# A change to a kernel

A Trainium2 kernel in raw Bass for eight cores. Each change is traced through the code before it is run; then its result is given, and at the end why.

## The inputs

From the reference program:

~~~python
kernel_name = 'mk_seq_postln_d1_jaxref_2048_fbcebd'
def setup_inputs(seed: int = 0):
    np.random.seed(seed)
    _w = jnp.asarray
    def _L0_attn_setup():
        import jax, jax.numpy as jnp
        import numpy as np
        D_MODEL = 2048
        N_HEADS = 16
        HEAD_DIM = D_MODEL // N_HEADS
        NEG_BIG = -1e+30
        key = jax.random.key(seed)
        ks = jax.random.split(key, 9)
        B, T = (2, 2048)
        s_in = 1.0 / np.sqrt(D_MODEL)
        s_hd = 1.0 / np.sqrt(D_MODEL)
        return {'q_input': jax.random.normal(ks[0], (B, T, D_MODEL), dtype=jnp.float32), 'Wq': jax.random.normal(ks[1], (D_MODEL, D_MODEL), dtype=jnp.float32) * s_in, 'bq': jnp.zeros((D_MODEL,), dtype=jnp.float32), 'Wk': jax.random.normal(ks[2], (HEAD_DIM, D_MODEL), dtype=jnp.float32) * s_in, 'bk': jnp.zeros((HEAD_DIM,), dtype=jnp.float32), 'Wv': jax.random.normal(ks[3], (HEAD_DIM, D_MODEL), dtype=jnp.float32) * s_in, 'bv': jnp.zeros((HEAD_DIM,), dtype=jnp.float32), 'Wo': jax.random.normal(ks[4], (D_MODEL, D_MODEL), dtype=jnp.float32) * s_hd, 'bo': jnp.zeros((D_MODEL,), dtype=jnp.float32)}
    _L0_attn_in = _L0_attn_setup()
    def _L0_ffn_setup():
        import jax, jax.numpy as jnp
        import numpy as np
        B, S, D, H = (4, 2048, 2048, 8192)
        def fwht(x):
            orig_shape = x.shape
            n = orig_shape[-1]
            x = x.reshape(-1, n)
            h = 1
            while h < n:
                xb = x.reshape(-1, n // (2 * h), 2, h)
                a = xb[:, :, 0, :]
                b = xb[:, :, 1, :]
                x = jnp.stack([a + b, a - b], axis=2).reshape(-1, n)
                h *= 2
            scale = jnp.asarray(1.0 / np.sqrt(n), dtype=x.dtype)
            return (x * scale).reshape(orig_shape)
        key = jax.random.key(seed)
        kx, k1, k2, k3 = jax.random.split(key, 4)
        x = jax.random.normal(kx, (B, S, D), dtype=jnp.float32)
        W1 = jax.random.normal(k1, (H, D), dtype=jnp.float32) * (1.0 / np.sqrt(D))
        W2 = jax.random.normal(k2, (D, H), dtype=jnp.float32) * (1.0 / np.sqrt(H))
        W3 = jax.random.normal(k3, (H, D), dtype=jnp.float32) * (1.0 / np.sqrt(D))
        return {'x': x, 'W1': W1, 'W2': W2, 'W3': W3}
    _L0_ffn_in = _L0_ffn_setup()
    _d = {
        "L0_attn_q_input": _L0_attn_in["q_input"],
        "L0_attn_Wq": _L0_attn_in["Wq"],
        "L0_attn_bq": _L0_attn_in["bq"],
        "L0_attn_Wk": _L0_attn_in["Wk"],
        "L0_attn_bk": _L0_attn_in["bk"],
        "L0_attn_Wv": _L0_attn_in["Wv"],
        "L0_attn_bv": _L0_attn_in["bv"],
        "L0_attn_Wo": _L0_attn_in["Wo"],
        "L0_attn_bo": _L0_attn_in["bo"],
        "L0_ffn_W1": _L0_ffn_in["W1"],
        "L0_ffn_W2": _L0_ffn_in["W2"],
        "L0_ffn_W3": _L0_ffn_in["W3"],
    }
    _x0 = _d["L0_attn_q_input"]
    _d["L0_attn_q_input"] = jax.random.normal(jax.random.fold_in(jax.random.key(seed), 1), (2, 4096, 2048), dtype=_x0.dtype)
    del _x0
    return _d
~~~

## The kernel

This version passes the check below. Parts that the changes do not touch are left out, as marked.

~~~python
import contextlib
import numpy as np
import ml_dtypes
import concourse.bass as bass
import concourse.mybir as mybir
from concourse.alu_op_type import AluOpType as ALU
from concourse.bass_utils import run_bass_kernel_spmd
F32 = mybir.dt.float32
BF16 = mybir.dt.bfloat16
U8 = mybir.dt.uint8
AF = mybir.ActivationFunctionType
AX = mybir.AxisListType
B, T, D, HN, HD, HF = 2, 4096, 2048, 16, 128, 8192
DC = D // 128
J = 8
NG = 4
SC = float(1.0 / np.sqrt(128.0))
FW = float(1.0 / np.sqrt(8192.0))
EPS_LN = 1.0e-5
def build_program():
    nc = bass.Bass("TRN2", target_bir_lowering=False)
    XBT = nc.dram_tensor("XBT", [D, T], BF16, kind="ExternalInput")
    XW = nc.dram_tensor("XW", [128, DC * 1536], BF16, kind="ExternalInput")
    XOWN = nc.dram_tensor("XOWN", [1024, D], F32, kind="ExternalInput")
    WQH = nc.dram_tensor("WQH", [12, 128, DC * 128], BF16, kind="ExternalInput")
    WKS = nc.dram_tensor("WKS", [128, DC * 128], BF16, kind="ExternalInput")
    WVS = nc.dram_tensor("WVS", [128, DC * 128], BF16, kind="ExternalInput")
    WOS = nc.dram_tensor("WOS", [4, 128, 16 * 512], BF16, kind="ExternalInput")
    W1S = nc.dram_tensor("W1S", [64, 128, DC * 128], BF16, kind="ExternalInput")
    W3S = nc.dram_tensor("W3S", [64, 128, DC * 128], BF16, kind="ExternalInput")
    W2S = nc.dram_tensor("W2S", [4, 32, 128, 1024], BF16, kind="ExternalInput")
    BQC = nc.dram_tensor("BQC", [128, 16], F32, kind="ExternalInput")
    BKC = nc.dram_tensor("BKC", [128, 1], F32, kind="ExternalInput")
    BVR = nc.dram_tensor("BVR", [128, 128], F32, kind="ExternalInput")
    BOR = nc.dram_tensor("BOR", [128, D], F32, kind="ExternalInput")
    CONSTI = nc.dram_tensor("CONSTI", [128, 256], BF16, kind="ExternalInput")
    MASKI = nc.dram_tensor("MASKI", [128, 128], BF16, kind="ExternalInput")
    EPSI = nc.dram_tensor("EPSI", [128, 2], F32, kind="ExternalInput")
    OUT = nc.dram_tensor("OUT", [J, 128, D], F32, kind="ExternalOutput")
    X1D = nc.dram_tensor("X1D", [J, 128, D], F32)
    stack = contextlib.ExitStack()
    with stack:
        ent = stack.enter_context
        def sem(name):
            return ent(nc.semaphore(name))
        GA = ent(nc.sbuf_tensor("GA", [128, 209920], U8))
        CB = ent(nc.sbuf_tensor("CB", [128, 256], BF16))
        BQ = ent(nc.sbuf_tensor("BQ", [128, 16], F32))
        BK = ent(nc.sbuf_tensor("BK", [128, 1], F32))
        BVB = ent(nc.sbuf_tensor("BVB", [128, 128], F32))
        RS = ent(nc.sbuf_tensor("RS", [128, 16], F32))
        LNS = ent(nc.sbuf_tensor("LNS", [128, 256], F32))
        EPSB = ent(nc.sbuf_tensor("EPSB", [128, 2], F32))
        PS = ent(nc.psum_tensor("PS", [128, 4096], F32))
        pb = [PS[:, i * 512:i * 512 + 512] for i in range(8)]
        dCB = sem("dCB")
        dMask = sem("dMask")
# ... lines 58 to 63 left out
        dWV = sem("dWV")
        dXW = [sem("dXW%d" % i) for i in range(16)]
        dWQH = [sem("dWQH%d" % i) for i in range(6)]
        dXTB = [sem("dXTB%d" % i) for i in range(3)]
        dR = [sem("dR%d" % i) for i in range(8)]
        dWO = [sem("dWO%d" % i) for i in range(4)]
        dAT = [sem("dAT%d" % i) for i in range(2)]
        dX1T = sem("dX1T")
        dW1 = [sem("dW1%d" % i) for i in range(3)]
        dW3 = [sem("dW3%d" % i) for i in range(3)]
        dX1W = sem("dX1W")
        dX1R = sem("dX1R")
        dW2 = [sem("dW2%d" % i) for i in range(16)]
        dOUT = [sem("dOUT%d" % i) for i in range(8)]
        dOUTR = [sem("dOUTR%d" % i) for i in range(4)]
        tK = sem("tK")
        tV = sem("tV")
        tQ = sem("tQ")
        tQK = sem("tQK")
        tAV = sem("tAV")
        tAT = sem("tAT")
        tO = sem("tO")
        tG = sem("tG")
        tL = sem("tL")
        tH = sem("tH")
        tW2 = sem("tW2")
        tDend = sem("tDend")
        vQ = sem("vQ")
        vV = sem("vV")
        vInit = sem("vInit")
        vSum = sem("vSum")
        vRec = sem("vRec")
        vAN = sem("vAN")
        vAT = sem("vAT")
        vO = sem("vO")
        vBN = sem("vBN")
        vAggr = sem("vAggr")
        vNM = sem("vNM")
        vHM = sem("vHM")
        vX1 = sem("vX1")
        vBf = sem("vBf")
        vLast = sem("vLast")
        vD = sem("vD")
        vBN2 = sem("vBN2")
        vAggr2 = sem("vAggr2")
        vNB2 = sem("vNB2")
        vNM2 = sem("vNM2")
        sK = sem("sK")
        sQ = sem("sQ")
        sE = sem("sE")
        sLn = sem("sLn")
        sRs = sem("sRs")
        sSil = sem("sSil")
        sHid = sem("sHid")
        sLn2 = sem("sLn2")
        sRs2 = sem("sRs2")
        sNM2 = sem("sNM2")
        pMask = sem("pMask")
        pBO = sem("pBO")
        block = ent(nc.Block())
        GB = GA.bitcast(BF16)
        GF = GA.bitcast(F32)
        def vb(off, n):
            return GB[:, off // 2: off // 2 + n]
        def vf(off, n):
            return GF[:, off // 4: off // 4 + n]
        O_R = 0
        O_WO = 65536
        O_B = 131072
        O_C = 163840
        O_KT = 163840
        O_VP = 172032
        O_MASK = 180736
        O_PB = 181248
        O_AN = 191488
        O_BO = 197632
        O_XTM = 205824
        O_XTB = 0
        O_WK = 49152
        O_WQ = 57344
        O_XW = 81920
        R = vf(O_R, J * D)
        kT = vb(O_KT, 4096)
        VW = 136
        vP = vb(O_VP, 32 * VW)
        vP3 = vP.rearrange("p (s x) -> p s x", x=VW)
        maskP = vb(O_MASK, 128)
        NP = 10
        pbuf = [vb(O_PB + i * 1024, 512) for i in range(NP)]
        attn = [vb(O_AN + i * 1024, 512) for i in range(2)]
        bo = vf(O_BO, 2048)
        x1tm = vb(O_XTM, 2048)
        q5 = vb(O_B, DC * 1024).rearrange("p (k g x h) -> p k g x h", k=J, g=NG, h=4)
        q4r = vb(O_B, DC * 1024).rearrange("p (k g x) -> p k g x", k=J, g=NG)
        x1T4 = vb(O_B, DC * 1024).rearrange("p (k c x) -> p k c x", k=J, c=DC)
# ... lines 159 to 163 left out
        xw3 = vb(O_XW, DC * 1536).rearrange("p (c x) -> p c x", c=DC)
        w1b = [vb(O_C + i * 4096, 2048) for i in range(3)]
        w3b = [vb(O_C + 12288 + i * 4096, 2048) for i in range(3)]
        O_SIL = O_C + 24576
# ... lines 168 to 171 left out
        O_SPARE = O_SIL + 14336
        O_W2 = O_SIL + 16384
        NW2 = 16
        w2b = [vb(o, 1024) for o in
               [O_W2, O_W2 + 2048]
               + [O_C + sl * 4096 + o for sl in (1, 2, 0) for o in (0, 2048, 12288, 14336)]
               + [O_SIL, O_SIL + 2048]]
        O_HID = [(O_WO, O_R), (O_WO + 32768, O_R + 32768)]
        def hid_off(t, th):
            return O_HID[th][t // 32] + t % 32 * 1024
        def sum_off(i, th):
            return O_HID[th][0] + i * 2048
        def diff_off(i, th):
            if i > 0:
                return O_HID[th][1] + (i - 1) * 2048
            return O_SPARE if th == 0 else O_HID[0][1] + 15 * 2048
        def out_tile(m_at, th):
            i, r = m_at // 4, m_at % 4
            return (sum_off(i, th) if r < 2 else diff_off(i, th)) + r % 2 * 1024
        O_X1 = [O_B + k * 8192 for k in range(4)] + [O_WO + k * 8192 for k in range(4)]
        x1 = [vf(o, 2048) for o in O_X1]
        IDN = CB[:, 0:128]
        H128 = CB[:, 128:256]
        NU = J * NG
        def n_exp(k, g):
            return NG * 4 * (k * (k + 1) // 2) + g * 4 * (k + 1)
        tiles = [(k, g, it) for k in range(J) for g in range(NG) for it in range(4 * (k + 1))]
        NT = len(tiles)
        def score_bank(n):
            return (0, 1, 7)[n % 3]
        def p_tile(n):
            return pbuf[n % NP]
        def quarter_of(k, it):
            return max(0, it - 4 * k)
        def n_diag(k, g, it):
            return 4 * (k * NG + g) + it - 4 * k + 1
        def av_bank(u):
            return 2 + 2 * (u % 2)
        NL = 12
# ... lines 211 to 214 left out
        def use_of(n):
            t, th = units[n]
            return t if t < 64 - NL or th == 0 else t + NL
        def last_unit(use):
            return max(n for n in range(128) if use_of(n) == use)
        def g_bank(n):
            return (2, 4, 0, 6)[n % 4]
        LAG = 3
        UT = 2 * NG
        def turn_at(u):
            return 3 if u < NG else 5
        def kv_at(blk, v, i):
            t = 1 + 7 * (blk - 6) + 3 * v
            return t + (3 * i // 64 if v else 3 * i // 16)
        def o_from(k):
            return 26 + 78 * k
        def o_at(k, i):
            if k < J - 2:
                return o_from(k) + 70 * i // 64 + 2 * (i // 16)
            return o_from(k) + 74 * i // 32 + 2 * (i // 16) if i < 32 else NT
        def o_bank(k, oc):
            if k < J - 2:
                return 6
            return (6, 6, 6, 0)[oc] if k == J - 2 else (1, 7, 6, 0)[oc]
        def rstd_at(k):
            return o_from(k) + 78
        def norm_at(k):
            return o_from(k) + 80
        def bo_at(nn):
            k, g, it = tiles[nn]
            if k == 1 and it in (1, 2):
                return 2 * g + it - 1
            if k in (3, 4) and it in (1, 3, 5, 7) and 4 * (k - 3) + g < 6:
                return 8 + 4 * (4 * (k - 3) + g) + it // 2
            return None
        def q_bank(h):
            return 2 * h if h < 4 else 2 * (h % 2)
        def k_bank(blk):
            return 6 if blk >= 6 else 4 + 2 * (blk % 2)
        def v_bank(blk):
            return 6 if blk >= 6 else 5 + 2 * (blk % 2)
        def row_stats(k):
            return LNS[:, k * 32:k * 32 + 32]
        def d_bank(ps_, tt):
            return (0, 1, 6, 7)[tt] if ps_ % 2 else 2 + tt
        def heads(t):
            return t.rearrange("p (h x) -> p h x", h=4)
        def tensor(e):
            def mm(out, lhsT, rhs, start, stop, tp=None):
                if tp is None:
                    return e.matmul(out, lhsT, rhs, start=start, stop=stop,
                                    skip_group_check=True)
                return e.matmul(out, lhsT, rhs, start=start, stop=stop,
                                skip_group_check=True, tile_position=tp)
            def q_mm(h, c, w):
                for th in range(2):
                    m = mm(pb[q_bank(h) + th][:], w, xw3[:, c, th * 512:th * 512 + 512],
                           c == 0, c == DC - 1)
                if c == DC - 1:
                    m.then_inc(tQ, 1)
            def q_head(h):
                e.wait_ge(dWQH[(h - 4) % 6], 16 * ((h - 4) // 6 + 1))
                e.wait_ge(sQ, h - 3 if h < 6 else h - 1)
                e.wait_ge(vQ, h - 3 if h < 6 else h - 1)
                for c in range(DC):
                    q_mm(h, c, wqh[(h - 4) % 6][:, c * 128:c * 128 + 128])
            def k_mm(blk, c):
                m = mm(pb[k_bank(blk)][:], wkB[:, c * 128:c * 128 + 128],
                       xtb[blk % 3][:, c * 512:c * 512 + 512], c == 0, c == DC - 1)
                if c == DC - 1:
                    m.then_inc(tK, 1)
            def v_mm(blk, i):
                kt, c = i // 16, i % 16
                m = mm(pb[v_bank(blk)][:, kt * 128:kt * 128 + 128],
                       xtb[blk % 3][:, c * 512 + kt * 128:c * 512 + kt * 128 + 128],
                       wvB[:, c * 128:c * 128 + 128], c == 0, c == DC - 1)
                if i == 63:
                    m.then_inc(tV, 1)
            def kv_block(blk):
                if blk == 0:
# ... lines 295 to 297 left out
                    e.wait_ge(vQ, 4)
                elif blk >= 2:
                    e.wait_ge(sK, blk - 1)
                    e.wait_ge(vV, blk - 1)
                e.wait_ge(dXTB[blk % 3], 16 * (blk // 3 + 1))
                for c in range(DC):
                    k_mm(blk, c)
                for i in range(64):
                    v_mm(blk, i)
            for c in range(DC):
                e.wait_ge(dXW[c], 16)
                for h in range(4):
                    q_mm(h, c, xw3[:, c, 1024 + h * 128:1024 + h * 128 + 128])
            for h in (4, 5, 6):
                q_head(h)
            for blk in range(4):
                kv_block(blk)
                q_head(7 + blk)
            q_head(11)
            kv_block(4)
            for h in (12, 13, 14, 15):
                q_head(h)
            kv_block(5)
            def turn(u):
                e.wait_ge(vAN, u + 1)
                for j in range(4):
                    m = mm(pb[av_bank(u)][:, j * 128:j * 128 + 128],
                           attn[u % 2][:, j * 128:j * 128 + 128], IDN, True, True)
                m.then_inc(tAT, 1)
            def av(k, g, it):
                u = k * NG + g
                nn = n_exp(k, g) + it
                if it == 0 and u >= 2:
                    e.wait_ge(vAT if u - 2 < UT else vAN, u - 1)
                if it == 0 and g == 0:
                    e.wait_ge(vV, k + 1)
                q0 = quarter_of(k, it)
                if it < 4 * k:
                    e.wait_ge(sE, nn + 1)
                else:
                    e.wait_ge(pMask, n_diag(k, g, it))
                for j in range(q0, 4):
                    o = av_bank(u) * 512 + j * 256
                    m = mm(PS[:, o:o + 129], p_tile(nn)[:, j * 128:j * 128 + 128],
                           vP3[:, it, 0:129], it == 0 and j % 2 == 0, it == 4 * k + j)
                m.then_inc(tAV, 1)
            def o_mm(k, i):
# ... lines 345 to 389 left out
            for k in range(J):
                for g in range(NG):
                    u = k * NG + g
                    for it in range(4 * (k + 1)):
# ... lines 394 to 401 left out
                        mm(pb[score_bank(nn)][:, c0:512], kT[:, it * 128:it * 128 + 128],
                           q4r[:, k, g, c0:512], True, True).then_inc(tQK, 1)
                        if nn >= LAG:
                            av(*tiles[nn - LAG])
                        if 0 < u <= UT and it == turn_at(u):
                            turn(u - 1)
                        beside(nn)
# ... lines 409 to 413 left out
            def chain(n, w, bank):
                th = units[n][1]
                for c in range(DC):
                    m = mm(pb[bank][:], w[:, c * 128:c * 128 + 128],
                           x1T4[:, 4 * th:4 * th + 4, c, :], c == 0, c == DC - 1)
                return m
            def h128(n):
                e.wait_ge(vHM, n + 1)
                mm(pb[g_bank(n)][:], H128, hbuf[n % 2], True, True).then_inc(tH, 1)
            for n in range(128):
                if n == 0:
                    e.wait_ge(dX1T, 64)
                elif n == 2:
                    e.wait_ge(dX1T, 128)
                    e.wait_ge(vO, 32)
                elif n >= 4:
                    e.wait_ge(sHid, n - 3)
                w = use_of(n)
                e.wait_ge(dW1[w % 3], 16 * (w // 3 + 1))
                chain(n, w1b[w % 3], g_bank(n)).then_inc(tG, 1)
                if n > 0:
                    h128(n - 1)
                if n >= 4:
                    e.wait_ge(vHM, n - 3)
                e.wait_ge(dW3[w % 3], 16 * (w // 3 + 1))
                chain(n, w3b[w % 3], g_bank(n) + 1).then_inc(tL, 1)
            def down(ps_, i, tt):
                th, pair = ps_ // 4, 32 * ps_ + i // 2
                if ps_ % 4 == 0 and tt == 0 and i % 4 == 0:
                    e.wait_ge(vLast, 16 * th + i // 4 + 1)
                e.wait_ge(dW2[pair % NW2], 16 * (pair // NW2 + 1))
                if i == 0 and ps_ > 1:
                    e.wait_ge(vD, 4 * (ps_ - 2) + tt + 1)
                d = mm(pb[d_bank(ps_, tt)][:], vb(out_tile(i, th) + tt * 256, 128),
                       w2b[pair % NW2][:, i % 2 * 512:i % 2 * 512 + 512], i == 0, i == 63)
                if tt == 3 and i % 2 == 1:
                    d.then_inc(tW2, 1)
                elif i == 63:
                    d.then_inc(tDend, 1)
            e.wait_ge(sHid, 126)
            e.wait_ge(vHM, 126)
            for ps_ in range(8):
                last = 16 if ps_ == 7 else 4
                if ps_ == 1:
                    e.wait_ge(sHid, 128)
                for i in range(64 - last):
                    for tt in range(4):
                        down(ps_, i, tt)
                    if ps_ == 0 and i == 1:
                        h128(127)
                for tt in range(4):
                    for i in range(64 - last, 64):
                        down(ps_, i, tt)
        def vector(e):
            e.memset(vP3[:, :, 128:129], 1.0).then_inc(vInit, 1)
            def q_out(h):
                e.wait_ge(tQ, h + 1)
                e.tensor_scalar_add(q5[:, 4:8, h // 4, :, h % 4], heads(pb[q_bank(h) + 1]),
                                    BQ[:, h:h + 1]).then_inc(vQ, 1)
            def v_out(blk):
                e.wait_ge(tV, blk + 1)
                e.tensor_add(vP3[:, 4 * blk:4 * blk + 4, 0:128], heads(pb[v_bank(blk)]),
                             BVB[:].unsqueeze(1).to_broadcast([128, 4, 128])).then_inc(vV, 1)
            e.wait_ge(dBQ, 16)
# ... lines 478 to 488 left out
            def divide(u):
                ps = PS[:, av_bank(u) * 512:av_bank(u) * 512 + 1024].rearrange("p (h x) -> p h x", h=4)
                rs = RS[:, (u % 2) * 8:(u % 2) * 8 + 4]
                rec = RS[:, (u % 2) * 8 + 4:(u % 2) * 8 + 8]
                e.wait_ge(tAV, n_exp(*divmod(u + 1, NG)))
                e.tensor_scalar_add(rs, ps[:, :, 128], 1e-30).then_inc(vSum, 1)
                e.wait_ge(vSum, u + 1)
                e.reciprocal(rec, rs).then_inc(vRec, 1)
                e.wait_ge(vRec, u + 1)
                if 2 <= u < UT + 2:
                    e.wait_ge(tAT, u - 1)
                elif u >= UT + 2:
                    e.wait_ge(dAT[u % 2], 16 * ((u - UT) // 2))
                e.tensor_mul(heads(attn[u % 2]), ps[:, :, 0:128],
                             rec.unsqueeze(2).to_broadcast([128, 4, 128])).then_inc(vAN, 1)
            def turned(u):
                k, g = u // NG, u % NG
                e.wait_ge(tAT, u + 1)
                e.tensor_copy(q4r[:, k, g, :], pb[av_bank(u)][:]).then_inc(vAT, 1)
            def o_out(k, oc):
                r = R[:, k * 2048 + oc * 512:k * 2048 + oc * 512 + 512]
                st = row_stats(k)
                e.wait_ge(pBO, 4 * k + oc + 1)
                e.wait_ge(tO, 4 * k + oc + 1)
                e.tensor_add(r, pb[o_bank(k, oc)][:], r).then_inc(vO, 1)
                e.wait_ge(vO, 4 * k + oc + 1)
                e.bn_stats(st[:, oc * 6:oc * 6 + 6], r).then_inc(vBN, 1)
                if oc == 3:
                    e.wait_ge(vBN, 4 * k + 4)
                    e.bn_aggr(st[:, 24:26], st[:, 0:24]).then_inc(vAggr, 1)
            def norm(k):
                st = row_stats(k)
                e.wait_ge(sRs, k + 1)
                e.wait_ge(dX1T, 16 * k)
                e.tensor_scalar(x1tm, R[:, k * 2048:k * 2048 + 2048], st[:, 24:25], st[:, 27:28],
                                op0=ALU.subtract, op1=ALU.mult).then_inc(vNM, 1)
            def beside(nn):
                for blk in (6, 7):
                    if kv_at(blk, 1, 63) == nn:
                        v_out(blk)
                for k in range(J - 1):
                    for oc in range(4):
                        if o_at(k, 16 * oc + 15) == nn:
                            o_out(k, oc)
                    if k < J - 2 and norm_at(k) == nn:
                        norm(k)
# ... lines 535 to 551 left out
            def residual(k):
                st = row_stats(k)
                r = R[:, k * 2048:k * 2048 + 2048]
                e.wait_ge(vNM, k + 1)
                e.tensor_scalar(r, r, st[:, 24:25], st[:, 27:28],
                                op0=ALU.subtract, op1=ALU.mult).then_inc(vX1, 1)
            done = 0
            def eight(i, th, q):
# ... lines 560 to 562 left out
                X = bfX.rearrange("p (t x) -> p t x", t=8)
                Xp = bfX.rearrange("p (a b x) -> p a b x", a=2, b=2)
                Yp = bfY.rearrange("p (a b x) -> p a b x", a=2, b=2)
                Y = bfY.rearrange("p (t x) -> p t x", t=8)
# ... lines 567 to 579 left out
            def four(h, j, th):
                nonlocal done
                v = vb(O_HID[th][h], 16384).rearrange("p (a j x) -> p a j x", a=4, j=8)[:, :, j, :]
                X = bfX.rearrange("p (a x) -> p a x", a=4)
                for q in range(2):
# ... lines 585 to 591 left out
                    done += 4
            def two(i, th):
                nonlocal done
                a = vb(sum_off(i, th), 1024)
                b = vb(O_HID[th][1] + i * 2048, 1024)
                e.wait_ge(vBf, done)
                if 16 * th + i > 0:
                    e.wait_ge(vLast, 16 * th + i)
                e.tensor_sub(vb(diff_off(i, th), 1024), a, b).then_inc(vBf, 1)
                e.tensor_add(a, a, b).then_inc(vLast, 1)
                done += 1
            def transform(n):
                i, r = n // 16 - 1, n % 16
                if 0 <= i < 6 and r < 8:
                    eight(i, r // 4, r % 4)
                elif 108 <= n < 112:
                    eight(6, 0, n - 108)
                elif 72 <= n < 80:
                    four(0, n - 72, 0)
                elif 88 <= n < 96:
                    four(0, n - 88, 1)
                elif n == 116:
                    eight(7, 0, 0)
                    eight(7, 0, 1)
                elif n in (117, 118):
                    eight(7, 0, n - 115)
                elif 119 <= n < 127:
                    four(1, n - 119, 0)
            for n in range(128):
                if n >= 2:
                    e.wait_ge(tH, n - 1)
                e.wait_ge(sSil, n + 1)
                e.wait_ge(tL, n + 1)
                e.tensor_mul(hbuf[n % 2], silu[n % 2], pb[g_bank(n) + 1][:]).then_inc(vHM, 1)
                if 2 <= n < 10:
                    residual(n - 2)
                transform(n)
            def quarter(ps_, tt):
                k, dq = 4 * (ps_ // 4) + tt, ps_ % 4
                if tt < 3:
                    e.wait_ge(tDend, 3 * ps_ + tt + 1)
                else:
                    e.wait_ge(tW2, 32 * (ps_ + 1))
                if dq == 0 and tt == 0:
                    e.wait_ge(dX1R, 64 * (ps_ // 4 + 1))
                r = x1[k][:, dq * 512:dq * 512 + 512]
                e.tensor_add(r, pb[d_bank(ps_, tt)][:], r).then_inc(vD, 1)
                e.wait_ge(vD, 4 * ps_ + tt + 1)
                e.bn_stats(row_stats(k)[:, dq * 6:dq * 6 + 6], r).then_inc(vBN2, 1)
            def normalise(k):
                st = row_stats(k)
                x = x1[k][:, 1024:2048]
                e.wait_ge(vBN2, 16 * (k // 4) + 12 + k % 4 + 1)
                e.bn_aggr(st[:, 24:26], st[:, 0:24]).then_inc(vAggr2, 1)
                e.wait_ge(sRs2, k + 1)
                e.wait_ge(vAggr2, k + 1)
                e.tensor_scalar(st[:, 28:29], st[:, 24:25], st[:, 27:28], -1.0,
                                op0=ALU.mult, op1=ALU.mult).then_inc(vNB2, 1)
                e.tensor_scalar(x, x, st[:, 24:25], st[:, 27:28],
                                op0=ALU.subtract, op1=ALU.mult).then_inc(vNM2, 1)
            for i in range(16):
                two(i, 0)
            for i in (6, 7):
                for q in range(4):
                    eight(i, 1, q)
            for ps_ in range(8):
                for tt in range(4):
                    quarter(ps_, tt)
                    if ps_ == 3 or ps_ == 7:
                        normalise(4 * (ps_ // 4) + tt)
                if ps_ == 0:
                    for j in range(8):
                        four(1, j, 1)
                elif ps_ == 1:
                    for i in range(16):
                        two(i, 1)
        def scalar(e):
            def q_out(h):
                e.wait_ge(tQ, h + 1)
                e.activation(q5[:, 0:4, h // 4, :, h % 4], heads(pb[q_bank(h)]), AF.Identity,
                             bias=BQ[:, h:h + 1]).then_inc(sQ, 1)
            def k_out(blk):
                e.wait_ge(tK, blk + 1)
                e.activation(kT[:, blk * 512:blk * 512 + 512], pb[k_bank(blk)][:], AF.Identity,
                             bias=BK[:]).then_inc(sK, 1)
            e.wait_ge(dBQ, 16)
            for h in range(7):
# ... lines 679 to 690 left out
            def rstd(k):
                st = row_stats(k)
                e.wait_ge(vAggr, k + 1)
                e.activation(st[:, 26:27], st[:, 25:26], AF.Ln, bias=EPSB[:, 1:2]).then_inc(sLn, 1)
                e.wait_ge(sLn, k + 1)
                e.activation(st[:, 27:28], st[:, 26:27], AF.Exp, scale=-0.5).then_inc(sRs, 1)
            e.wait_ge(dEPS, 16)
            for k in range(J):
                for g in range(NG):
                    u = k * NG + g
                    for it in range(4 * (k + 1)):
                        nn = n_exp(k, g) + it
                        c0 = 128 * quarter_of(k, it)
                        e.wait_ge(tQK, nn + 1)
                        if nn >= NP:
                            e.wait_ge(tAV, nn - NP + 1)
                        e.activation(p_tile(nn)[:, c0:512], pb[score_bank(nn)][:, c0:512], AF.Exp,
                                     scale=SC).then_inc(sE, 1)
                        for blk in (6, 7):
                            if kv_at(blk, 0, 15) == nn:
# ... lines 711 to 716 left out
            def hid_out(n):
                t, th = units[n]
                e.wait_ge(tH, n + 1)
                if (t, th) == (32, 0):
                    e.wait_ge(dX1W, 128)
                e.activation(vb(hid_off(t, th), 512), pb[g_bank(n)][:], AF.Identity,
                             scale=FW).then_inc(sHid, 1)
            for n in range(128):
                e.wait_ge(tG, n + 1)
                if n >= 2:
                    e.wait_ge(vHM, n - 1)
                e.activation(silu[n % 2], pb[g_bank(n)][:], AF.Silu).then_inc(sSil, 1)
                if n > 0:
                    hid_out(n - 1)
            def normalise(k):
                st = row_stats(k)
                x = x1[k][:, 0:1024]
                e.wait_ge(vAggr2, k + 1)
                e.activation(st[:, 26:27], st[:, 25:26], AF.Ln, bias=EPSB[:, 1:2]).then_inc(sLn2, 1)
                e.wait_ge(sLn2, k + 1)
                e.activation(st[:, 27:28], st[:, 26:27], AF.Exp, scale=-0.5).then_inc(sRs2, 1)
                e.wait_ge(sRs2, k + 1)
                e.wait_ge(vNB2, k + 1)
                e.activation(x, x, AF.Identity, bias=st[:, 28:29],
                             scale=st[:, 27:28]).then_inc(sNM2, 1)
            hid_out(127)
            for k in range(8):
                normalise(k)
        def gpsimd(e):
            e.dma_start(BQ[:], BQC[:]).then_inc(dBQ, 16)
            e.dma_start(BK[:], BKC[:]).then_inc(dBK, 16)
            e.dma_start(BVB[:], BVR[:]).then_inc(dBV, 16)
            e.dma_start(maskP, MASKI[:]).then_inc(dMask, 16)
            e.dma_start(EPSB[:], EPSI[:]).then_inc(dEPS, 16)
            e.dma_start(CB[:], CONSTI[:]).then_inc(dCB, 16)
            e.wait_ge(dXW[12], 16)
            for h in range(4, 16):
                if h >= 7:
                    e.wait_ge(tQ, h - 3)
                e.dma_start(wqh[(h - 4) % 6], WQH[h - 4]).then_inc(dWQH[(h - 4) % 6], 16)
            e.dma_start(bo, BOR[:]).then_inc(dBO, 16)
            e.wait_ge(dBO, 16)
            def r_load(k):
                e.dma_start(R[:, k * 2048:k * 2048 + 2048],
                            XOWN[k * 128:k * 128 + 128, :]).then_inc(dR[k], 16)
            e.wait_ge(dMask, 16)
            e.wait_ge(tV, 6)
            r_load(0)
            r_load(1)
            for nn in range(NT):
                k, g, it = tiles[nn]
                if nn == 16:
                    e.wait_ge(tV, 8)
                    for kr in range(2, 8):
                        r_load(kr)
                if it >= 4 * k:
                    q0 = 128 * quarter_of(k, it)
                    p = p_tile(nn)[:, q0:q0 + 128]
                    e.wait_ge(sE, nn + 1)
                    e.tensor_tensor(p, p, maskP, op=ALU.mult).then_inc(pMask, 1)
                if bo_at(nn) is not None:
                    kr, oc = bo_at(nn) // 4, bo_at(nn) % 4
                    r = R[:, kr * 2048 + oc * 512:kr * 2048 + oc * 512 + 512]
                    if oc == 0:
                        e.wait_ge(dR[kr], 16)
                    e.tensor_add(r, r, bo[:, oc * 512:oc * 512 + 512]).then_inc(pBO, 1)
            for k in range(8):
                e.wait_ge(vX1, k + 1)
                e.dma_start(X1D[k], R[:, k * 2048:k * 2048 + 2048]).then_inc(dX1W, 16)
            e.wait_ge(dX1W, 128)
            e.wait_ge(tL, 128)
            for k in range(4):
                e.dma_start(x1[k], X1D[k]).then_inc(dX1R, 16)
            e.wait_ge(dX1R, 64)
            e.wait_ge(tW2, 128)
            for k in range(4, 8):
                e.dma_start(x1[k], X1D[k]).then_inc(dX1R, 16)
            for k in range(4):
                e.wait_ge(sNM2, k + 1)
                e.wait_ge(vNM2, k + 1)
                e.dma_start(OUT[k], x1[k]).then_inc(dOUT[k], 16)
            for k in range(4, 8):
                e.wait_ge(sNM2, k + 1)
                e.dma_start(OUT[k][:, 0:1024], x1[k][:, 0:1024]).then_inc(dOUT[k], 16)
            for k in range(8):
                e.wait_ge(dOUT[k], 16)
        def sync(e):
            for c in range(DC):
                e.dma_start(xw3[:, c, :], XW[:, c * 1536:c * 1536 + 1536]).then_inc(dXW[c], 16)
            e.dma_start(wkB, WKS[:]).then_inc(dWK, 16)
            e.dma_start(wvB, WVS[:]).then_inc(dWV, 16)
            for blk in range(8):
                if blk >= 3:
                    e.wait_ge(tV, blk - 2)
                src = XBT.rearrange("(c p) s -> p c s", p=128)[:, :, blk * 512:blk * 512 + 512]
                e.dma_start(xtb[blk % 3].rearrange("p (c s) -> p c s", c=16), src
                            ).then_inc(dXTB[blk % 3], 16)
            for u in range(UT, NU):
                e.wait_ge(vAN, u + 1)
                e.dma_start_transpose(q4r[:, u // NG, u % NG, :].rearrange("p (j x) -> p j x", j=4),
                                      attn[u % 2]).then_inc(dAT[u % 2], 16)
                for k in range(J - 2):
                    if n_exp(*divmod(u + 1, NG)) <= norm_at(k) < n_exp(*divmod(u + 2, NG)):
                        e.wait_ge(vNM, k + 1)
                        e.dma_start_transpose(x1T4[:, k], x1tm).then_inc(dX1T, 16)
            def w_load(use):
                e.dma_start(w1b[use % 3], W1S[wuse[use]]).then_inc(dW1[use % 3], 16)
                e.dma_start(w3b[use % 3], W3S[wuse[use]]).then_inc(dW3[use % 3], 16)
            e.wait_ge(tAV, NT)
            e.wait_ge(dAT[1], 16 * (NU - UT) // 2)
            w_load(0)
            w_load(1)
            for k in range(J - 2, J):
                e.wait_ge(vNM, k + 1)
                e.dma_start_transpose(x1T4[:, k], x1tm).then_inc(dX1T, 16)
            w_load(2)
            def w2_load(pair):
                dq, mp = (pair // 32) % 4, pair % 32
                e.dma_start(w2b[pair % NW2], W2S[dq, mp]).then_inc(dW2[pair % NW2], 16)
            for use in range(3, 52 + 24):
                n = last_unit(use - 3)
                e.wait_ge(tG, n + 1)
                e.dma_start(w1b[use % 3], W1S[wuse[use]]).then_inc(dW1[use % 3], 16)
                e.wait_ge(tL, n + 1)
                e.dma_start(w3b[use % 3], W3S[wuse[use]]).then_inc(dW3[use % 3], 16)
                if use == 70:
                    w2_load(0)
                    w2_load(1)
            for use in range(73, 76):
                e.wait_ge(tL, last_unit(use) + 1)
                for pair in range(4 * (use - 73) + 2, 4 * (use - 73) + 6):
                    w2_load(pair)
            e.wait_ge(vHM, 128)
            for pair in range(14, NW2):
                w2_load(pair)
            for pair in range(NW2, 256):
                e.wait_ge(tW2, pair - NW2 + 1)
                w2_load(pair)
            for k in range(4, 8):
                e.wait_ge(vNM2, k + 1)
                e.dma_start(OUT[k][:, 1024:2048],
                            x1[k][:, 1024:2048]).then_inc(dOUTR[k - 4], 16)
            for k in range(4):
                e.wait_ge(dOUTR[k], 16)
        block.tensor(tensor)
        block.vector(vector)
        block.scalar(scalar)
        block.gpsimd(gpsimd)
        block.sync(sync)
    return nc
def _host_inputs(inputs):
    f32 = np.float32
    x = np.asarray(inputs["L0_attn_q_input"], f32)
# ... lines 870 to 880 left out
    C = np.ascontiguousarray
    bfc = ml_dtypes.bfloat16
    WQS = C(Wq[:512].reshape(512, 16, 128).transpose(2, 1, 0)).astype(bfc)
    WQH = C(Wq[512:].reshape(12, 128, 16, 128).transpose(0, 3, 2, 1)).reshape(12, 128, 2048).astype(bfc)
    WOS = C(Wo.reshape(4, 512, 16, 128).transpose(0, 3, 2, 1)).reshape(4, 128, 16 * 512).astype(bfc)
    WKS = C(Wk.reshape(128, 16, 128).transpose(2, 1, 0)).reshape(128, 16 * 128).astype(bfc)
    WVS = C(Wv.reshape(128, 16, 128).transpose(2, 1, 0)).reshape(128, 16 * 128).astype(bfc)
# ... lines 888 to 897 left out
    CONST = np.zeros((128, 256), dtype=bf)
    CONST[:, 0:128] = np.eye(128, dtype=bf)
    def hadamard(n):
        M = np.array([[1.0]], dtype=np.float32)
        while M.shape[0] < n:
            M = np.block([[M, M], [M, -M]])
        return M
# ... lines 905 to 909 left out
    for core in range(8):
# ... lines 911 to 928 left out
def kernel(**inputs):
    in_maps = _host_inputs(inputs)
    nc = build_program()
    res = run_bass_kernel_spmd(nc, in_maps, core_ids=list(range(8)))
    out = np.empty((B, T, D), dtype=np.float32)
    for core in range(8):
        b, r = core // 4, core % 4
        o = np.asarray(res.results[core]["OUT"])
        out[b].reshape(8, 4, 4, 32, D)[:, :, r] = o.reshape(8, 4, 32, D)
    return out
~~~

## The check

Each version is built for the chip and then run in the instruction-level simulator with its race detector on. The run must end, and the outputs must be finite and agree with the reference within bounds. A version can fail by a data race, a semaphore race, a deadlock, NaN or inf, wrong values, a read of memory that it has not written, or a refusal by the build. The simulator fills memory that was never written with NaN and refuses most reads of bytes that still belong to an earlier tile.

## Change 1, to the kernel above

~~~diff
--- before.py
+++ after.py
@@ -74,8 +74,8 @@
         dX1W = sem("dX1W")
         dX1R = sem("dX1R")
         dW2 = [sem("dW2%d" % i) for i in range(16)]
-        dOUT = [sem("dOUT%d" % i) for i in range(8)]
-        dOUTR = [sem("dOUTR%d" % i) for i in range(4)]
+        dOUTL = sem("dOUTL")
+        dOUTR = sem("dOUTR")
         tK = sem("tK")
         tV = sem("tV")
         tQ = sem("tQ")
@@ -90,6 +90,7 @@
         tDend = sem("tDend")
         vQ = sem("vQ")
         vV = sem("vV")
+        vWarm = sem("vWarm")
         vInit = sem("vInit")
         vSum = sem("vSum")
         vRec = sem("vRec")
@@ -106,7 +107,7 @@
         vD = sem("vD")
         vBN2 = sem("vBN2")
         vAggr2 = sem("vAggr2")
-        vNB2 = sem("vNB2")
+        vNeg2 = sem("vNeg2")
         vNM2 = sem("vNM2")
         sK = sem("sK")
         sQ = sem("sQ")
@@ -117,6 +118,7 @@
         sHid = sem("sHid")
         sLn2 = sem("sLn2")
         sRs2 = sem("sRs2")
+        sNB2 = sem("sNB2")
         sNM2 = sem("sNM2")
         pMask = sem("pMask")
         pBO = sem("pBO")
@@ -257,6 +259,9 @@
             return LNS[:, k * 32:k * 32 + 32]
         def d_bank(ps_, tt):
             return (0, 1, 6, 7)[tt] if ps_ % 2 else 2 + tt
+        ACOLS = 640
+        def pieces(k):
+            return [(640, 2048)] if k < 7 else [(640, 1344), (1344, 2048)]
         def heads(t):
             return t.rearrange("p (h x) -> p h x", h=4)
         def tensor(e):
@@ -304,9 +309,17 @@
                     k_mm(blk, c)
                 for i in range(64):
                     v_mm(blk, i)
-            for c in range(DC):
+            e.wait_ge(vWarm, 1)
+            for i in range(6):
+                mm(pb[0][:], pbuf[0][:, 0:128], pbuf[0], True, True)
+            for c in range(DC - 2):
                 e.wait_ge(dXW[c], 16)
                 for h in range(4):
+                    q_mm(h, c, xw3[:, c, 1024 + h * 128:1024 + h * 128 + 128])
+            e.wait_ge(dXW[DC - 2], 16)
+            e.wait_ge(dXW[DC - 1], 16)
+            for h in range(4):
+                for c in (DC - 2, DC - 1):
                     q_mm(h, c, xw3[:, c, 1024 + h * 128:1024 + h * 128 + 128])
             for h in (4, 5, 6):
                 q_head(h)
@@ -438,33 +451,44 @@
                 e.wait_ge(dW3[w % 3], 16 * (w // 3 + 1))
                 chain(n, w3b[w % 3], g_bank(n) + 1).then_inc(tL, 1)
             def down(ps_, i, tt):
+                if (ps_, tt) == (7, 3):
+                    down_part(ps_, i, tt, 0, 256, pb[7][:, 0:256])
+                    down_part(ps_, i, tt, 256, 512, pb[2][:, 0:256])
+                else:
+                    down_part(ps_, i, tt, 0, 512, pb[d_bank(ps_, tt)][:])
+            def down_part(ps_, i, tt, c0, c1, out):
                 th, pair = ps_ // 4, 32 * ps_ + i // 2
                 if ps_ % 4 == 0 and tt == 0 and i % 4 == 0:
                     e.wait_ge(vLast, 16 * th + i // 4 + 1)
                 e.wait_ge(dW2[pair % NW2], 16 * (pair // NW2 + 1))
                 if i == 0 and ps_ > 1:
-                    e.wait_ge(vD, 4 * (ps_ - 2) + tt + 1)
-                d = mm(pb[d_bank(ps_, tt)][:], vb(out_tile(i, th) + tt * 256, 128),
-                       w2b[pair % NW2][:, i % 2 * 512:i % 2 * 512 + 512], i == 0, i == 63)
-                if tt == 3 and i % 2 == 1:
+                    e.wait_ge(vD, 4 * (ps_ - 2) + tt + 1 if c0 == 0 else 25)
+                d = mm(out, vb(out_tile(i, th) + tt * 256, 128),
+                       w2b[pair % NW2][:, i % 2 * 512 + c0:i % 2 * 512 + c1], i == 0, i == 63)
+                if c1 == 512 and tt == 3 and i % 2 == 1:
                     d.then_inc(tW2, 1)
                 elif i == 63:
                     d.then_inc(tDend, 1)
             e.wait_ge(sHid, 126)
             e.wait_ge(vHM, 126)
             for ps_ in range(8):
-                last = 16 if ps_ == 7 else 4
+                last = 24 if ps_ == 7 else 4
                 if ps_ == 1:
                     e.wait_ge(sHid, 128)
                 for i in range(64 - last):
                     for tt in range(4):
                         down(ps_, i, tt)
-                    if ps_ == 0 and i == 1:
+                    if ps_ == 0 and i == 7:
                         h128(127)
-                for tt in range(4):
+                for tt in range(4 if ps_ < 7 else 3):
                     for i in range(64 - last, 64):
                         down(ps_, i, tt)
+            for i in range(64 - last, 64):
+                down_part(7, i, 3, 0, 256, pb[7][:, 0:256])
+            for i in range(64 - last, 64):
+                down_part(7, i, 3, 256, 512, pb[2][:, 0:256])
         def vector(e):
+            e.memset(vf(O_PB, 256), 0.0).then_inc(vWarm, 1)
             e.memset(vP3[:, :, 128:129], 1.0).then_inc(vInit, 1)
             def q_out(h):
                 e.wait_ge(tQ, h + 1)
@@ -620,36 +644,51 @@
             for n in range(128):
                 if n >= 2:
                     e.wait_ge(tH, n - 1)
+                if n == 127:
+                    two(0, 0)
+                    two(1, 0)
                 e.wait_ge(sSil, n + 1)
                 e.wait_ge(tL, n + 1)
                 e.tensor_mul(hbuf[n % 2], silu[n % 2], pb[g_bank(n) + 1][:]).then_inc(vHM, 1)
                 if 2 <= n < 10:
                     residual(n - 2)
                 transform(n)
+            def add_stats(ps_, tt, c0, c1, ps, nth, into):
+                k, dq = 4 * (ps_ // 4) + tt, ps_ % 4
+                r = x1[k][:, dq * 512 + c0:dq * 512 + c1]
+                e.tensor_add(r, ps, r).then_inc(vD, 1)
+                e.wait_ge(vD, nth)
+                e.bn_stats(into, r).then_inc(vBN2, 1)
+            def stats2(k, i):
+                return row_stats(k if k < 7 else 0)[:, 6 * i:6 * i + 6]
             def quarter(ps_, tt):
-                k, dq = 4 * (ps_ // 4) + tt, ps_ % 4
                 if tt < 3:
                     e.wait_ge(tDend, 3 * ps_ + tt + 1)
+                elif ps_ < 7:
+                    e.wait_ge(tW2, 32 * (ps_ + 1))
+                if ps_ % 4 == 0 and tt == 0:
+                    e.wait_ge(dX1R, 64 * (ps_ // 4 + 1))
+                if (ps_, tt) == (7, 3):
+                    e.wait_ge(tDend, 25)
+                    add_stats(7, 3, 0, 256, pb[7][:, 0:256], 32, stats2(7, 3))
+                    e.wait_ge(tW2, 256)
+                    add_stats(7, 3, 256, 512, pb[2][:, 0:256], 33, stats2(7, 4))
                 else:
-                    e.wait_ge(tW2, 32 * (ps_ + 1))
-                if dq == 0 and tt == 0:
-                    e.wait_ge(dX1R, 64 * (ps_ // 4 + 1))
-                r = x1[k][:, dq * 512:dq * 512 + 512]
-                e.tensor_add(r, pb[d_bank(ps_, tt)][:], r).then_inc(vD, 1)
-                e.wait_ge(vD, 4 * ps_ + tt + 1)
-                e.bn_stats(row_stats(k)[:, dq * 6:dq * 6 + 6], r).then_inc(vBN2, 1)
+                    add_stats(ps_, tt, 0, 512, pb[d_bank(ps_, tt)][:], 4 * ps_ + tt + 1,
+                              stats2(4 * (ps_ // 4) + tt, ps_ % 4))
             def normalise(k):
                 st = row_stats(k)
-                x = x1[k][:, 1024:2048]
-                e.wait_ge(vBN2, 16 * (k // 4) + 12 + k % 4 + 1)
-                e.bn_aggr(st[:, 24:26], st[:, 0:24]).then_inc(vAggr2, 1)
+                all_stats = st[:, 0:24] if k < 7 else row_stats(0)[:, 0:30]
+                e.wait_ge(vBN2, 16 * (k // 4) + 12 + k % 4 + 1 + (k == 7))
+                e.bn_aggr(st[:, 24:26], all_stats).then_inc(vAggr2, 1)
+                e.wait_ge(vAggr2, k + 1)
+                e.tensor_scalar_mul(st[:, 28:29], st[:, 24:25], -1.0).then_inc(vNeg2, 1)
                 e.wait_ge(sRs2, k + 1)
-                e.wait_ge(vAggr2, k + 1)
-                e.tensor_scalar(st[:, 28:29], st[:, 24:25], st[:, 27:28], -1.0,
-                                op0=ALU.mult, op1=ALU.mult).then_inc(vNB2, 1)
-                e.tensor_scalar(x, x, st[:, 24:25], st[:, 27:28],
-                                op0=ALU.subtract, op1=ALU.mult).then_inc(vNM2, 1)
-            for i in range(16):
+                for c0, c1 in pieces(k):
+                    x = x1[k][:, c0:c1]
+                    e.tensor_scalar(x, x, st[:, 24:25], st[:, 27:28],
+                                    op0=ALU.subtract, op1=ALU.mult).then_inc(vNM2, 1)
+            for i in range(2, 16):
                 two(i, 0)
             for i in (6, 7):
                 for q in range(4):
@@ -730,18 +769,24 @@
                     hid_out(n - 1)
             def normalise(k):
                 st = row_stats(k)
-                x = x1[k][:, 0:1024]
+                x = x1[k][:, 0:ACOLS]
                 e.wait_ge(vAggr2, k + 1)
                 e.activation(st[:, 26:27], st[:, 25:26], AF.Ln, bias=EPSB[:, 1:2]).then_inc(sLn2, 1)
                 e.wait_ge(sLn2, k + 1)
                 e.activation(st[:, 27:28], st[:, 26:27], AF.Exp, scale=-0.5).then_inc(sRs2, 1)
                 e.wait_ge(sRs2, k + 1)
-                e.wait_ge(vNB2, k + 1)
-                e.activation(x, x, AF.Identity, bias=st[:, 28:29],
+                e.wait_ge(vNeg2, k + 1)
+                e.activation(st[:, 29:30], st[:, 28:29], AF.Identity,
+                             scale=st[:, 27:28]).then_inc(sNB2, 1)
+                e.wait_ge(sNB2, k + 1)
+                e.activation(x, x, AF.Identity, bias=st[:, 29:30],
                              scale=st[:, 27:28]).then_inc(sNM2, 1)
+                e.wait_ge(sNM2, k + 1)
+                e.dma_start(OUT[k][:, 0:ACOLS], x).then_inc(dOUTL, 16)
             hid_out(127)
             for k in range(8):
                 normalise(k)
+            e.wait_ge(dOUTL, 16 * 8)
         def gpsimd(e):
             e.dma_start(BQ[:], BQC[:]).then_inc(dBQ, 16)
             e.dma_start(BK[:], BKC[:]).then_inc(dBK, 16)
@@ -791,15 +836,6 @@
             e.wait_ge(tW2, 128)
             for k in range(4, 8):
                 e.dma_start(x1[k], X1D[k]).then_inc(dX1R, 16)
-            for k in range(4):
-                e.wait_ge(sNM2, k + 1)
-                e.wait_ge(vNM2, k + 1)
-                e.dma_start(OUT[k], x1[k]).then_inc(dOUT[k], 16)
-            for k in range(4, 8):
-                e.wait_ge(sNM2, k + 1)
-                e.dma_start(OUT[k][:, 0:1024], x1[k][:, 0:1024]).then_inc(dOUT[k], 16)
-            for k in range(8):
-                e.wait_ge(dOUT[k], 16)
         def sync(e):
             for c in range(DC):
                 e.dma_start(xw3[:, c, :], XW[:, c * 1536:c * 1536 + 1536]).then_inc(dXW[c], 16)
@@ -849,15 +885,19 @@
             e.wait_ge(vHM, 128)
             for pair in range(14, NW2):
                 w2_load(pair)
+            def store(k):
+                for i, (c0, c1) in enumerate(pieces(k)):
+                    e.wait_ge(vNM2, k + i + 1)
+                    e.dma_start(OUT[k][:, c0:c1], x1[k][:, c0:c1]).then_inc(dOUTR, 16)
             for pair in range(NW2, 256):
                 e.wait_ge(tW2, pair - NW2 + 1)
                 w2_load(pair)
+                if pair == 176:
+                    for k in range(4):
+                        store(k)
             for k in range(4, 8):
-                e.wait_ge(vNM2, k + 1)
-                e.dma_start(OUT[k][:, 1024:2048],
-                            x1[k][:, 1024:2048]).then_inc(dOUTR[k - 4], 16)
-            for k in range(4):
-                e.wait_ge(dOUTR[k], 16)
+                store(k)
+            e.wait_ge(dOUTR, 16 * 9)
         block.tensor(tensor)
         block.vector(vector)
         block.scalar(scalar)
~~~

### Trace

1. Hunks in order.
 - Semaphores: `dOUT` and `dOUTR` lists become single `dOUTL`, `dOUTR`. `vNB2` becomes `vNeg2`. `vWarm`, `sNB2` are new.
 - `ACOLS`, `pieces`: column split 0:640 / 640:2048, with k=7's right part in two.
 - Tensor start: six warm matmuls from `pbuf[0]` into bank 0. The last two contraction chunks are regrouped per head.
 - `down`: (7,3) is split into halves in banks 7 and 2, `last` is 24 in pass 7, and `h128(127)` moves from i=1 to i=7.
 - Vector: warm memset; `two(0,0)`, `two(1,0)` move into n=127; `quarter`/`normalise` rewritten, row 7 statistics kept in row 0 of `LNS`.
 - Scalar: own bias product, stores columns 0:640. Gpsimd: final stores removed. Sync: stores at pair 176 and at the end.

2. Warm matmuls. `e.memset(vf(O_PB, 256), 0.0)` writes 1024 bytes at 181248, exactly the 512 bf16 of `pbuf[0]`. The mask ends at 180992 and `vP` at 180736, so nothing else is hit. The tensor engine waits `vWarm` 1. Stationary 128 columns and moving 512 columns give one bank of output. Could the first exponential overwrite `pbuf[0]` too early? It waits `tQK` 1, raised by a matmul that comes after the warm ones on an engine whose matmuls complete in program order. That also orders it after the memset. Bank 0 is next written by head 0, c=0 with start set, so zeros do not persist.

3. Regrouped projection. c=0..13 runs as before; then both `dXW[14]` and `dXW[15]` are waited for, and each head does c=14, then 15. `tQ` rises at c=15, still head order 0,1,2,3. Head 0 is evacuated from banks 0/1 while heads 1..3 write banks 2..7; head 4 reuses bank 0 only after `sQ` 1 and `vQ` 1. Accumulation in each bank still starts once.

4. Early `two`. Are the inputs complete at n=127? `two(0,0)` and `two(1,0)` use tiles 0..3 and 32..35. These need `four(0, 0..3)` and `four(1, 0..3)`, issued at n=72..75 and n=119..122. `four(1,7,0)` is at n=126. So every th=0 stage precedes n=127, and `e.wait_ge(vBf, done)` covers completion under the running count. The bodies of `eight` and `four` are partly left out, and their internal counts are unchanged. `diff_off(0,0)` is `O_SPARE`, at O_SIL+14336, clear of W2 slots at O_SIL..+4096 and at O_W2. `diff_off(1,0)` overwrites the b operand of `two(0,0)`, after the wait on `vLast` 1.

5. Cycle around `h128(127)`? In pass 0, i=0 needs `vLast` 1 and i=4 needs `vLast` 2; both come before the n=127 multiply. At i=7 the tensor engine waits `vHM` 128, which waits `tL` 128 and `sSil` 128, both independent of the moved matmul. At i=8 it needs `vLast` 3, from `two(2,0)` after the loop, before the th=1 eights that may need the last hidden tile. No cycle. Bank 6 is free in pass 0 (banks 2..5), and pass 1 waits `sHid` 128. The remaining loop `range(2, 16)` gives 16 `vLast` increments in all.

6. Pass 7 banks. `d_bank(7,*)` is 0,1,6,7. The second half of tt=3 goes to bank 2, last used by (6,0). Its first write waits `vD` 25, and `quarter(6,0)` raises exactly 4*6+0+1 = 25. The first half waits 4*5+3+1 = 24 for bank 7. Start is set at i=0 in each separate bank, so no group clears another. Vector reads bank 7 after `tDend` 25 while the tensor engine writes bank 2: no collision. `quarter(6,1..3)` reads banks 3,4,5 meanwhile.

7. Counts. `tDend`: three per pass is 24, plus the first half at i=63 with c1=256, giving 25. `tW2`: only the c1=512 half counts, so 32 per pass and 256 in total. The `vD` waits 32 and 33 match the increments.

8. Weight slots with `last = 24`. The final 24 values of i are 12 pairs, 244..255. Interleaved i=0..39 raises `tW2` to 224+20 = 244. Pair 255 needs 255-16+1 = 240, already met. Within the tail, `tW2` rises only in the last piece, after all other readers in program order. No deadlock, and no slot is overwritten early.

9. Row 7 statistics. `stats2(7,i)` writes row 0, columns 0:30 for i=0..4. Columns 24:30 held mean, variance, log, rstd, negative mean and bias of k=0. Can scalar still be reading them? Vector's `normalise(1)` waits `sRs2` 2; scalar reaches that only after `e.wait_ge(sNM2, k+1)` for k=0. So the old reads and writes are done long before (7,3). Columns 0:6 are first overwritten at `quarter(4,3)`, after `vAggr2` 1 was waited. `bn_aggr` for k=7 waits `vBN2` 16+12+3+1+1 = 33, the total, and reads five groups of six.
 The groups cover 512,512,512,256,256 elements. Correct weighting requires counts in the six values; the Trainium skill does not say. The six-value layout is consistent with counted even/odd statistics, but this remains a residual doubt.

10. Normalisation. Vector: aggregate, wait `vAggr2`, write column 28, wait `sRs2`, normalise 640 onward. Scalar: `vAggr2`, Ln, Exp, wait `sRs2` and `vNeg2`, form column 29 as -mean*rstd, wait `sNB2`, normalise 0:640. Neither side waits for the other in a loop. The column ranges are disjoint, and `row_stats` is 32 wide, so 29 fits.

11. Stores. Scalar waits `sNM2` k+1 before its DMA; eight DMAs give 128, the final wait. Sync waits `vNM2` k+i+1: 1..7, then 8 and 9 for k=7; nine DMAs give 144, the final wait. Sharing a semaphore is safe because only the full total is waited on. Columns 0:640, 640:1344 and 1344:2048 cover the row. ScalarE and SP are both hardware-descriptor issuers in the DMA page of the Trainium skill, so the queue is legal.

12. Stores at pair 176. Sync has waited `tW2` 161, inside pass 5, then waits `vNM2` 1..4. These come from `normalise(0..3)` after pass 3, needing pairs below 128, scalar and gpsimd's `dX1R` 64. No cycle. `x1[0..3]` are not overwritten afterwards; `x1[4..7]` lie at `O_WO`.

13. Removed gpsimd block. Its waits served only the stores. Both loads to `x1` stay, and vector waits `dX1R` 64 and 128. No `vNB2` user remains.

14. Weighing: no ordering fault or cycle is found. The riskiest new access is the statistics write over row 0 columns 24:30, closed by scalar's `sNM2` wait ahead of `sRs2` 2. The unequal group sizes in `bn_aggr` leave a small numerical doubt. The forecast is a pass.

Verdict before the run: it passes the check (chance of passing: 88 in 100).

### Result

The version passed the check. It also gave the right result on a Trainium2 chip.

## Why change 1 passed

A near version failed with a data race:

~~~text
PsumBankConflict: PSUM bank conflict (core 0): DVE READ(PS) and the earlier PE WRITE(PS) both use PSUM bank 7, partitions 0-31, and nothing orders them: the earlier instruction is PE instruction #10682 and engine DVE is only synchronized with PE instructions through #10662.
Prior Instruction I-14824 :  PE Matmult out=[dt.float32@PS_set+3840:[[4096, 128], [1, 256]]] in=[dt.bfloat16@GA_set+89856:[[104960, 128], [1, 256]], dt.bfloat16@GA_set+30592:[[104960, 128], [1, 128]]] start_tensor_calc=False stop_tensor_calc=False tile_size=(128, 128) tile_position=(0, 0)  update:S[tW2]++1
[cut]
~~~

From that version to this one:

~~~diff
--- before.py
+++ after.py
@@ -451,5 +451,11 @@
                 e.wait_ge(dW3[w % 3], 16 * (w // 3 + 1))
                 chain(n, w3b[w % 3], g_bank(n) + 1).then_inc(tL, 1)
-            def down(ps_, i, tt, c0=0, c1=512):
+            def down(ps_, i, tt):
+                if (ps_, tt) == (7, 3):
+                    down_part(ps_, i, tt, 0, 256, pb[7][:, 0:256])
+                    down_part(ps_, i, tt, 256, 512, pb[2][:, 0:256])
+                else:
+                    down_part(ps_, i, tt, 0, 512, pb[d_bank(ps_, tt)][:])
+            def down_part(ps_, i, tt, c0, c1, out):
                 th, pair = ps_ // 4, 32 * ps_ + i // 2
                 if ps_ % 4 == 0 and tt == 0 and i % 4 == 0:
@@ -457,6 +463,6 @@
                 e.wait_ge(dW2[pair % NW2], 16 * (pair // NW2 + 1))
                 if i == 0 and ps_ > 1:
-                    e.wait_ge(vD, 4 * (ps_ - 2) + tt + 1)
-                d = mm(pb[d_bank(ps_, tt)][:, c0:c1], vb(out_tile(i, th) + tt * 256, 128),
+                    e.wait_ge(vD, 4 * (ps_ - 2) + tt + 1 if c0 == 0 else 25)
+                d = mm(out, vb(out_tile(i, th) + tt * 256, 128),
                        w2b[pair % NW2][:, i % 2 * 512 + c0:i % 2 * 512 + c1], i == 0, i == 63)
                 if c1 == 512 and tt == 3 and i % 2 == 1:
@@ -478,7 +484,8 @@
                     for i in range(64 - last, 64):
                         down(ps_, i, tt)
-            for c0 in (0, 256):
-                for i in range(64 - last, 64):
-                    down(7, i, 3, c0, c0 + 256)
+            for i in range(64 - last, 64):
+                down_part(7, i, 3, 0, 256, pb[7][:, 0:256])
+            for i in range(64 - last, 64):
+                down_part(7, i, 3, 256, 512, pb[2][:, 0:256])
         def vector(e):
             e.memset(vf(O_PB, 256), 0.0).then_inc(vWarm, 1)
@@ -647,8 +654,8 @@
                     residual(n - 2)
                 transform(n)
-            def add_stats(ps_, tt, c0, c1, nth, into):
+            def add_stats(ps_, tt, c0, c1, ps, nth, into):
                 k, dq = 4 * (ps_ // 4) + tt, ps_ % 4
                 r = x1[k][:, dq * 512 + c0:dq * 512 + c1]
-                e.tensor_add(r, pb[d_bank(ps_, tt)][:, c0:c1], r).then_inc(vD, 1)
+                e.tensor_add(r, ps, r).then_inc(vD, 1)
                 e.wait_ge(vD, nth)
                 e.bn_stats(into, r).then_inc(vBN2, 1)
@@ -664,9 +671,9 @@
                 if (ps_, tt) == (7, 3):
                     e.wait_ge(tDend, 25)
-                    add_stats(7, 3, 0, 256, 32, stats2(7, 3))
+                    add_stats(7, 3, 0, 256, pb[7][:, 0:256], 32, stats2(7, 3))
                     e.wait_ge(tW2, 256)
-                    add_stats(7, 3, 256, 512, 33, stats2(7, 4))
+                    add_stats(7, 3, 256, 512, pb[2][:, 0:256], 33, stats2(7, 4))
                 else:
-                    add_stats(ps_, tt, 0, 512, 4 * ps_ + tt + 1,
+                    add_stats(ps_, tt, 0, 512, pb[d_bank(ps_, tt)][:], 4 * ps_ + tt + 1,
                               stats2(4 * (ps_ // 4) + tt, ps_ % 4))
             def normalise(k):
~~~

The likeliest break was the last quarter of the down projection. `quarter(7, 3)` adds the first 256 columns after `e.wait_ge(tDend, 25)`, while the tensor engine still runs the other half. The rule, from the message and the PSUM page of the Trainium skill, is that order is needed per bank and quadrant, so disjoint columns do not help.

The near version kept both halves in bank 7. Its message names a PE write at `PS_set+3840`, which is 7*512+256, 256 columns wide, updating `tW2`: the second half. #10682 is 20 past #10662; its weight operand decodes to slot 13, pair 253, i=59, the twentieth matmul of `range(40, 64)`. So #10662 is likely the first half's i=63, the one that raises `tDend` to 25.

Here `down_part(7, i, 3, 256, 512, pb[2][:, 0:256])` moves that half to bank 2, and `add_stats` reads `pb[7]`, then `pb[2]` after `tW2` 256. Bank 2's former reader is `quarter(6, 0)`, whose `vD` increment is number 25; the wait `if c0 == 0 else 25` covers it. Bank 7 is guarded by `vD` 24. The statistics that borrow row 0 are safe because `normalise(1)` needs `sRs2` 2, which follows scalar's `sNM2` 1 wait.

The trace in hindsight. The forecast was right. Step 6 decided it: the halves in banks 7 and 2, `vD` 25 and 24, and the read of bank 7 beside writes to bank 2; step 7 supplied `tDend` 25 and `tW2` 256. Step 14 called the row 0 statistics the riskiest access; the near run shows the bank split was the place that had broken. Step 9's doubt over `bn_aggr` with groups of 512 and 256 is settled for these inputs by the simulator and, separately, by the correct chip result. Step 4 leaned on the partly printed `eight` and `four` for their internal counts.

To carry over. When an accumulation is split so that its first half is drained while the second still runs, check that the halves lie in different PSUM banks, and that the newly borrowed bank waits for its own last reader's count.
